# A change to a kernel

A Trainium2 kernel in raw Bass. Each change is traced through the code before it is run; then its result is given, and at the end why.

## The inputs

From the reference program:

~~~python
kernel_name = 'mk_flamingo_gated_d2_seqx_r4_c2dc47'
~~~

The reference program's inputs, by name, type and shape:

~~~text
x: float32 [8, 512, 256]
ctx_1024: float32 [8, 512, 256]
g_xattn: float32 [2]
g_ffn: float32 [2]
L0_xattn_igate_kernel: float32 [768, 4]
L0_xattn_igate_bias: float32 [4]
L0_xattn_fgate_kernel: float32 [768, 4]
L0_xattn_fgate_bias: float32 [4]
L0_xattn_outnorm_scale: float32 [256]
L0_ffn_W1: float32 [1024, 256]
L0_ffn_b1: float32 [1024]
L0_ffn_W2: float32 [256, 1024]
L0_ffn_b2: float32 [256]
L1_xattn_Wq: float32 [1024, 256]
L1_xattn_Wkv: float32 [2048, 256]
L1_xattn_W0: float32 [256, 1024]
L1_ffn_gate_w: float32 [256, 8]
L1_ffn_w1: float32 [8, 256, 512]
L1_ffn_w2: float32 [8, 512, 256]
~~~

## The kernel

This version passes the check below. Parts that the changes do not touch are left out, as marked.

~~~python
from contextlib import ExitStack
import concourse.bass as bass
from concourse import mybir
F32 = mybir.dt.float32
F32R = mybir.dt.float32r
BF16 = mybir.dt.bfloat16
U32 = mybir.dt.uint32
ALU = mybir.AluOpType
ACT = mybir.ActivationFunctionType
AX = mybir.AxisListType
P = 128
B, S, D = 8, 512, 256
NT = S // P
DC = D // P
TT = B * NT
H0, HD = 4, 64
F0 = 1024
H1 = 16
NE, FE = 8, 512
# ... lines 20 to 26 left out
HUGE = 1.0e30
class Steps:
    def __init__(self, eng, sem, per=0):
        self.eng, self.sem, self.per, self.base, self.n = eng, sem, per, 0, 0
    def begin(self, it):
        self.base, self.n = it * self.per, 0
    def __call__(self, ins):
        ins.then_inc(self.sem, 1)
        self.n += 1
        self.eng.wait_ge(self.sem, self.base + self.n)
    def end(self):
        assert self.n == self.per, (self.n, self.per)
def stand_alone(eng, k):
    eng.sem_inc(k.passed, 1)
# ... lines 41 to 48 left out
        self.xnT = sb("xnT", [P, DC, B * S])
        self.ident = sb("ident", [P, P])
        self.identb = sb("identb", [P, P], BF16)
        self.tg = sb("tanh_gates", [P, 4])
        self.neg_half = sb("neg_half", [P, 32])
# ... lines 54 to 62 left out
def load_phase(nc, k, d):
    ctx, sb, ps, sem = phase_scope(nc, "ld")
    with ctx:
        raw = sb("raw_gates", [P, 4])
        loaded, gates_in, blank, made = sem("loaded"), sem("gates_in"), sem("blank"), sem("made")
        with nc.Block() as block:
# ... lines 69 to 81 left out
            def _(pool):
                pool.memset(k.ident[:], 0.0).then_inc(blank, 1)
                pool.memset(k.identb[:], 0.0).then_inc(blank, 1)
                pool.memset(k.neg_half[:], -0.5).then_inc(blank, 1)
                pool.wait_ge(blank, 3)
                for m in (k.ident, k.identb):
                    pool.affine_select(out=m[:], in_=m[:], compare_op=ALU.not_equal, fill=1.0, base=0,
                                       pattern=[[-1, P]], channel_multiplier=1).then_inc(made, 1)
def norm_phase(nc, k, tag, rows=None, loads=None):
    ctx, sb, ps, sem = phase_scope(nc, tag)
    with ctx:
# ... lines 93 to 97 left out
        tp = [ps(f"turned{i}", [P, S]) for i in range(2 * DC)]
        v_step, rstd_ready, xn_ready = sem("v_step"), sem("rstd_ready"), sem("xn_ready")
        turned, copied = sem("turned"), sem("copied")
        with nc.Block() as block:
# ... lines 102 to 106 left out
            def _(dve):
                step = Steps(dve, v_step, 3)
                with dve.Fori(0, B // 2) as i:
                    for u in range(2):
                        b = 2 * i + u
                        step.begin(b)
                        for t in range(NT):
                            last = dve.bn_stats(stats[:, u, t, :], k.x[:, bass.ds(NT * b + t, 1), :])
                        step(last)
                        stand_alone(dve, k)
# ... lines 117 to 119 left out
                        step(dve.tensor_scalar(veps[:, u, :], mv[:, u, :, 1], EPS_LN, None, ALU.add))
                        step.end()
                        dve.wait_ge(rstd_ready, b + 1)
                        dve.wait_ge(turned, b + 1)
                        if rows is not None:
                            dve.wait_ge(copied, b + 1)
                        for t in range(NT):
                            last = dve.tensor_scalar(xn[:, u, t, :], k.x[:, bass.ds(NT * b + t, 1), :],
# ... lines 128 to 131 left out
            def _(pool):
                with pool.Fori(0, B // 2) as i:
                    for u in range(2):
                        b = 2 * i + u
                        pool.wait_ge(v_step, 3 * b + 3)
                        pool.tensor_tensor(rstd[:, u, :], veps[:, u, :], k.neg_half[:, 0:NT],
                                           ALU.pow).then_inc(rstd_ready, 1)
            @block.scalar
            def _(act):
                act.sem_inc(copied, 2)
                with act.Fori(0, B // 2) as i:
                    for u in range(2):
                        b = 2 * i + u
                        act.wait_ge(turned, b + 3)
                        if rows is not None:
                            act.activation(rows[:, bass.ds(NT * b, NT), :], xn[:, u, :, :], ACT.Copy)
                        for c in range(DC):
                            last = act.activation(k.xnT[:, c, bass.ds(S * b, S)], tp[2 * u + c][:], ACT.Copy)
                        last.then_inc(copied, 1)
            @block.tensor
            def _(pe):
                pe.sem_inc(turned, 2)
                with pe.Fori(0, B // 2) as i:
                    for u in range(2):
                        b = 2 * i + u
                        pe.wait_ge(xn_ready, b + 1)
                        pe.wait_ge(copied, b + 1)
                        for c in range(DC):
                            for t in range(NT):
                                last = pe.transpose(tp[2 * u + c][:, t * P:(t + 1) * P],
                                                    xn[:, u, t, c * P:(c + 1) * P], k.ident[:])
                        last.then_inc(turned, 1)
GP = P + B - 1
def mlstm_phase(nc, k, d):
    ctx, sb, ps, sem = phase_scope(nc, "ml")
    R = 32 * H0
    with ctx:
        acol = sb("a_cols", [P, NT, H0, 32])
        exp_nmax = sb("exp_negmax_cols", [P, NT, H0, 32])
        m_rows = sb("M_rows", [P, B, S])
        scale_row = sb("scale_row", [P, D])
        with ExitStack() as gctx:
            _gates(nc, k, d, gctx, acol, exp_nmax, m_rows, scale_row)
        kz = sb("k_padded", [P, 2, DC, 2, S])
        va = sb("v_and_ones", [P, 2, NT, H0, HD + 1])
        mr = sb("M_rows_of_batch", [P, 2, S])
        mb = sb("M_all_partitions", [P, 2, S])
        md = sb("M_diagonal", [P, 2, NT, P])
        dt = sb("D_T", [P, 2, NT, S])
        oT = sb("o_T", [HD + 1, H0, S])
        o = sb("o", [P, 2, NT, H0, HD + 1])
        sq = sb("squares", [P, NT * H0, HD])
        st = sb("head_stats", [P, 8, NT * H0])
        y = sb("y", [P, 2, NT, D])
        qk = [ps(f"qk{j}", [P, S]) for j in range(NT)]
        op = ps("o_psum", [P, S])
        tp = [ps(f"o_turned{i}", [P, NT, HD + 1]) for i in range(2)]
        m_in = [sem("m_in0"), sem("m_in1")]
        zeroed, kv_in = sem("zeroed"), [sem("kv_in0"), sem("kv_in1")]
        qk_ready = sem("qk_ready")
        c_done = sem("c_done")
        cv_done = sem("cv_done")
        mb_ready = sem("mb_ready")
        d_exp = sem("d_exp")
        masked = sem("masked")
        ot_ready = sem("ot_ready")
        t_done = sem("t_done")
        o_ready = sem("o_ready")
        v_step, sq_ready, rs_ready = sem("v_step"), sem("sq_ready"), sem("rs_ready")
        y_ready = sem("y_ready")
# ... lines 202 to 207 stand in the diff
                sp.wait_ge(zeroed, 2)
                with sp.Fori(0, B // 2) as i:
                    for u in range(2):
                        b = 2 * i + u
                        sp.wait_ge(cv_done, H0 * b + H0)
                        sp.wait_ge(mb_ready, H0 * b + H0)
                        for c in range(DC):
                            for half in range(2):
                                r = HD * half
                                sp.dma_start(kz[r:r + HD, u, c, half, :],
                                             d["ctxT"][c * P + r:c * P + r + HD, bass.ds(S * b, S)]).then_inc(kv_in[u], 16)
                        for h in range(H0):
                            r = 32 * h
                            sp.dma_start(mr[r:r + 1, u, :], m_rows[r:r + 1, bass.ds(b, 1), :].rearrange("p a s -> p (a s)")).then_inc(m_in[u], 16)
                        for j in range(NT):
                            src = d["ctx"][bass.ds(S * b + P * j, P), :].rearrange("p (h e) -> p h e", h=H0)
# ... lines 224 to 259 stand in the diff
                pool.sem_inc(masked, 1)
                pool.sem_inc(mb_ready, 2 * H0)
                huge = pool.to_reg(HUGE)
# ... lines 263 to 353 stand in the diff
                        step(dve.scalar_tensor_tensor(out=rows(0), in0=rows(0), scalar=0.0,
                                                      in1=exp_nmax[:, :, :, bass.ds(b, 1)].rearrange("p j h e -> p (j h e)"),
                                                      op0=ALU.add, op1=ALU.max))
                        step(dve.tensor_scalar(rows(0), rows(0), EPS_HEAD, None, ALU.add))
# ... lines 358 to 375 stand in the diff
    def sem(name):
        return ctx.enter_context(nc.semaphore(f"gate_{name}"))
    gk = sb("kernels", [P, 3 * DC, GP])
    gkc = sb("context_kernels", [P, DC, GP])
    bias = sb("bias", [P, 1])
    g = sb("preact", [P, S])
    e = sb("e", [P, S])
    lf = sb("log_f", [P, S])
    lfi = sb("log_f_on_i_rows", [P, S])
    zero = sb("zero", [P, S])
    cs = sb("cumsum", [P, S])
    a = sb("a", [P, S])
    m = sb("M", [P, S])
    r = sb("neg_max", [P, S])
    scale_in = sb("scale_in", [P, D])
    gp = ctx.enter_context(nc.psum_tensor("gate_psum", [P, S], F32))
    ap_ = ctx.enter_context(nc.psum_tensor("gate_a_turned", [P, S], F32))
    rp = ctx.enter_context(nc.psum_tensor("gate_r_turned", [P, S], F32))
    kernels_in, bias_in, scale_loaded = sem("kernels_in"), sem("bias_in"), sem("scale_loaded")
    summed, v_step, a_step, blank = sem("summed"), sem("v_step"), sem("a_step"), sem("blank")
    gates_done, moved, spread, turned, cols = (sem("gates_done"), sem("moved"), sem("spread"),
                                               sem("turned"), sem("cols"))
    with nc.Block() as block:
        @block.sync
        def _(sp):
            sp.dma_start(gk[:], d["gate_kernels"].rearrange("(c p) n -> p c n", p=P)).then_inc(kernels_in, 16)
            sp.dma_start(bias[:], d["gate_bias"]).then_inc(bias_in, 16)
            sp.dma_start(scale_in[:], d["outnorm_scale"].rearrange("(a n) -> a n", a=1).broadcast_to([P, D])).then_inc(scale_loaded, 16)
            sp.wait_ge(v_step, 3)
            sp.wait_ge(blank, 2)
            for h in range(H0):
                sp.dma_start(lfi[32 * h:32 * h + B, :], lf[32 * h + B:32 * h + 2 * B, :]).then_inc(moved, 16)
            sp.wait_ge(v_step, 6)
            for h in range(H0):
                sp.dma_start(m_rows[32 * h:32 * h + 1, :, :], m[32 * h:32 * h + B, :]).then_inc(spread, 16)
            sp.wait_ge(spread, 16 * H0)
        @block.gpsimd
        def _(pool):
            pool.memset(lfi[:], 0.0).then_inc(blank, 1)
            pool.memset(zero[:], 0.0).then_inc(blank, 1)
        @block.tensor
        def _(pe):
            pe.wait_ge(summed, 1)
            for b in range(B):
                for n in range(2 * DC):
                    c = n % DC
                    w = gk[:, c, :] if n < DC else gkc[:, c, :]
                    mv = k.xnT if n < DC else k.ctxT
                    last = pe.matmul(gp[:], w[:, B - 1 - b:B - 1 - b + P], mv[:, c, b * S:(b + 1) * S],
                                     start=(b == 0 and n == 0), stop=(b == B - 1 and n == 2 * DC - 1))
            last.then_inc(gates_done, 1)
            pe.wait_ge(v_step, 7)
            for t in range(NT):
                pe.transpose(ap_[:, t * P:(t + 1) * P], a[:, t * P:(t + 1) * P], k.ident[:])
                last = pe.transpose(rp[:, t * P:(t + 1) * P], r[:, t * P:(t + 1) * P], k.ident[:])
            last.then_inc(turned, 1)
        @block.scalar
        def _(act):
            act.wait_ge(bias_in, 16)
            act.wait_ge(gates_done, 1)
            act.activation(g[:], gp[:], ACT.Identity, bias=bias[:]).then_inc(a_step, 1)
            act.wait_ge(v_step, 1)
            act.activation(e[:], e[:], ACT.Exp, scale=-1.0).then_inc(a_step, 1)
            act.wait_ge(v_step, 2)
            act.activation(e[:], e[:], ACT.Ln).then_inc(a_step, 1)
            act.wait_ge(turned, 1)
            act.activation(exp_nmax[:].rearrange("p j h e -> p (j h e)"), rp[:], ACT.Exp)
        @block.vector
        def _(dve):
            dve.wait_ge(kernels_in, 16)
            dve.tensor_tensor(gkc[:], gk[:, DC:2 * DC, :], gk[:, 2 * DC:3 * DC, :], ALU.add).then_inc(summed, 1)
            dve.wait_ge(scale_loaded, 16)
            dve.tensor_scalar(scale_row[:], scale_in[:], k.tg[:, 0:1], None, ALU.mult)
            step = Steps(dve, v_step)
# ... lines 450 to 452 left out
            step(dve.tensor_scalar(e[:], e[:], 1.0, None, ALU.add))
# ... lines 454 to 456 left out
            step(dve.tensor_tensor_scan(cs[:], lfi[:], zero[:], 0.0, ALU.add, ALU.add))
# ... lines 458 to 461 left out
            dve.tensor_copy(acol[:].rearrange("p j h e -> p (j h e)"), ap_[:])
def bitnet_phase(nc, k, d):
    ctx, sb, ps, sem = phase_scope(nc, "bn")
    with ctx:
        w1q = sb("w1q", [P, DC, F0], BF16)
        w2q = sb("w2q", [P, F0 // P, D], BF16)
# ... lines 468 to 497 left out
        def each_batch(eng, before, body, after):
            before()
            body(0, True, False)
            with eng.Fori(1, LAST) as i:
                body(i, False, False)
            body(LAST, False, True)
            after()
        with nc.Block() as block:
            @block.vector
            def _(dve):
# ... lines 508 to 530 left out
                def scale_bias(b, t, first):
# ... lines 532 to 538 left out
                    dve.scalar_tensor_tensor(out=h[:, t, :], in0=hp[t % 2][:], scalar=col[:, 6, t:t + 1], in1=b1[:],
                                             op0=ALU.mult, op1=ALU.add).then_inc(h_ready, 1)
# ... lines 541 to 549 left out
                def add_out(b, n, t):
                    dve.wait_ge(biased, b + 1)
                    dve.wait_ge(mm2, n + 1)
                    xt = k.x[:, bass.ds(n, 1), :].rearrange("p a e -> p (a e)")
                    dve.scalar_tensor_tensor(out=xt, in0=op[t % 2][:], scalar=hcol[:, 3, t:t + 1], in1=xt,
                                             op0=ALU.mult, op1=ALU.add).then_inc(x_done, 1)
                def before():
                    dve.memset(round_col[:], ROUND).then_inc(const, 1)
                    q_stats(0)
                    q_shift(0)
                    q_scale(0)
                def body(b, first, last):
                    for t in range(NT):
                        n = NT * b + t
                        if not first:
                            add_out(b - 1, n - 4, t)
                        scale_bias(b, t, first)
                        if not (first and t == 0):
                            hidden_scale(n - 1, (t - 1) % NT)
                        if not last:
                            if t == 0:
                                q_stats(b + 1)
                            if t == 1:
                                q_shift(b + 1)
                            if t == 2:
                                dve.wait_ge(mm1, n + 1)
                                q_scale(b + 1)
                def after():
                    hidden_scale(TT - 1, NT - 1)
                    for t in range(NT):
                        add_out(LAST, NT * LAST + t, t)
                each_batch(dve, before, body, after)
            @block.gpsimd
            def _(pool):
# ... lines 584 to 588 left out
                def add_bias(b):
                    pool.wait_ge(normed, b + 1)
                    stand_alone(pool, k)
                    xs = k.x[:, bass.ds(NT * b, NT), :]
                    pool.tensor_tensor(xs, xs, b2[:], ALU.add).then_inc(biased, 1)
# ... lines 594 to 604 left out
                def hidden_round(n, t, early):
# ... lines 606 to 609 left out
                    pool.tensor_scalar(q2[:, t % 2, :], h[:, t, :], -ROUND, 1.0, ALU.add, ALU.mult).then_inc(q2_ready, 1)
                def before():
                    q_rstd(0)
                    add_bias(0)
                    q_round(0, True)
                def body(b, first, last):
                    for t in range(NT):
                        n = NT * b + t
                        if not (first and t == 0):
                            hidden_round(n - 1, (t - 1) % NT, first and t < 3)
                        if not last:
                            if t == 0:
                                q_rstd(b + 1)
                            if t == 1:
                                add_bias(b + 1)
                            if t == 2:
                                q_round(b + 1, False)
                def after():
                    hidden_round(TT - 1, NT - 1, False)
                each_batch(pool, before, body, after)
            @block.tensor
            def _(pe):
# ... lines 632 to 647 left out
                def turn(n, t, early):
                    pe.wait_ge(q2_ready, n + 1)
                    if not early:
                        pe.wait_ge(hT_ready, n)
                    for c in range(KF):
                        last = pe.transpose(hTp[:, c, :], q2[:, t % 2, c * P:(c + 1) * P], k.identb[:])
                    last.then_inc(turned2, 1)
# ... lines 655 to 662 left out
                def body(b, first, last):
                    for t in range(NT):
                        n = NT * b + t
                        first_product(b, t, first)
                        if not (first and t < 3):
                            second_product(n - 3, (t - 3) % NT, first)
                        if not (first and t < 2):
                            turn(n - 2, (t - 2) % NT, first and t == 2)
                def after():
                    second_product(TT - 3, NT - 3, False)
                    turn(TT - 2, NT - 2, False)
                    second_product(TT - 2, NT - 2, False)
                    turn(TT - 1, NT - 1, False)
                    second_product(TT - 1, NT - 1, False)
                each_batch(pe, lambda: None, body, after)
            @block.scalar
            def _(act):
                def copy_qT(b):
                    act.wait_ge(turned1, b + 1)
                    act.activation(qT[:], qTp[:], ACT.Copy).then_inc(qT_ready, 1)
# ... lines 683 to 691 left out
                def do_scale(n, t):
                    act.wait_ge(vb, 4 * n + 4)
                    act.activation(h[:, t, :], h[:, t, :], ACT.Identity, scale=hcol[:, 2, t:t + 1],
                                   bias=round_col[:]).then_inc(scaled, 1)
                def copy_hT(n, t, early):
# ... lines 697 to 699 left out
                    act.activation(hT[:, t % 2, :, :], hTp[:], ACT.Copy).then_inc(hT_ready, 1)
                def body(b, first, last):
                    for t in range(NT):
                        n = NT * b + t
                        if t == 0:
                            copy_qT(b)
                        do_gelu(n, t)
                        if not (first and t == 0):
                            do_scale(n - 1, (t - 1) % NT)
                        if not (first and t < 2):
                            copy_hT(n - 2, (t - 2) % NT, first)
                        if not last and t == 1:
                            act.wait_ge(turned1, b + 1)
                            normalize(b + 1)
                def after():
                    do_scale(TT - 1, NT - 1)
                    copy_hT(TT - 2, NT - 2, False)
                    copy_hT(TT - 1, NT - 1, False)
                each_batch(act, lambda: normalize(0), body, after)
def _ternary_weights(nc, k, d, ctx, w1q, w2q, b1, b2, wcol):
# ... lines 720 to 725 left out
    part = sb("abs_sums", [P, 2])
# ... lines 727 to 731 left out
    w_in, b_in, v_step, totals = [sem("w1_in"), sem("w2_in")], sem("b_in"), sem("v_step"), sem("totals")
    with nc.Block() as block:
        @block.sync
        def _(sp):
# ... lines 736 to 739 left out
            sp.dma_start(b1[:], d["b1"].rearrange("(a n) -> a n", a=1).broadcast_to([P, F0])).then_inc(b_in, 16)
            sp.dma_start(b2_in[:], d["b2"].rearrange("(a n) -> a n", a=1).broadcast_to([P, D])).then_inc(b_in, 16)
            sp.wait_ge(b_in, 32)
        @block.tensor
        def _(pe):
            pe.wait_ge(v_step, 3)
            pe.matmul(total[:], ones[:], part[:], start=True, stop=True).then_inc(totals, 1)
# ... lines 747 to 766 left out
def attention_phase(nc, k, d):
    ctx, sb, ps, sem = phase_scope(nc, "at")
    PAIRS = H1 // 2
    NSTEP = B * PAIRS
    TI = 2 * NT
    with ctx:
# ... lines 773 to 781 left out
        oT = sb("o_T", [P, S])
# ... lines 783 to 787 left out
        tp = [ps(f"turned{i}", [P, NT, P]) for i in range(2)]
# ... lines 789 to 797 left out
        av, o_copied, w0_done, x_added = sem("av"), sem("o_copied"), sem("w0_done"), sem("x_added")
# ... lines 799 to 807 left out
        with nc.Block() as block:
            @block.sync
            def _(sp):
# ... lines 811 to 825 left out
                def before():
                    for n in range(2):
                        load_qkv(n, n)
                        load_w0(n, n)
                    k_again(0, 0)
                    sp.wait_ge(v_psum, 1)
                    load_qkv(2, 0)
                def body(s, u, first, last):
                    if last:
                        return
                    k_again(s + 1, 1 - u)
                    sp.wait_ge(v_psum, s + 2)
                    load_qkv(s + 3, 1 - u)
                    if not first:
                        sp.wait_ge(w0_done, s)
                        load_w0(s + 1, 1 - u)
                steps(sp, before, body, lambda: (sp.wait_ge(wqkv_in[0], 16 * (NSTEP // 2 + 1)),
                                                 sp.wait_ge(wqkv_in[1], 16 * (NSTEP // 2 + 1))))
            @block.tensor
            def _(pe):
                def project(s, u, part, bank, done):
                    at = bass.ds(S * (s // PAIRS), S)
# ... lines 848 to 883 left out
                def turn(s, i, first):
                    pe.wait_ge(normed, TI * s + i + 1)
                    if not (first and i < 2):
                        pe.wait_ge((even_copied, odd_copied)[i % 2], NT * s + i // 2)
                    for j in range(NT):
                        last = pe.transpose(tp[i % 2][:, j, :], pr[:, i % 4, j * P:(j + 1) * P], k.ident[:])
                    last.then_inc(turned, 1)
                def weigh_v(s, u):
# ... lines 892 to 894 left out
                    pe.wait_ge(x_added, s + 1)
# ... lines 896 to 908 left out
                def before():
                    project_q(0, 0, True)
                    project_k(0, 0, True)
                    project_v(0, 0)
                    turn_v(0)
                def body(s, u, first, last):
# ... lines 915 to 934 left out
                def after():
                    for i in range(TI - 3, TI):
                        turn(NSTEP - 1, i, False)
                    weigh_v(NSTEP - 1, 1)
                    output(NSTEP - 1, 1)
                steps(pe, before, body, after)
            @block.scalar
            def _(act):
# ... lines 943 to 953 left out
                def copy_turned(s, u, i):
                    act.wait_ge(turned, TI * s + i + 1)
                    m = i % NT
                    act.activation(pT[:, u, i // NT, :, m * P:(m + 1) * P], tp[i % 2][:], ACT.Copy).then_inc(even_copied, 1)
                def copy_vT(s):
                    act.wait_ge(v_psum, s + 1)
                    act.activation(vT[:], jp[0][:], ACT.Copy).then_inc(vT_sb, 1)
                def copy_o(s):
                    act.wait_ge(av, s + 1)
                    act.activation(oT[:], op[:], ACT.Copy).then_inc(o_copied, 1)
                def before():
                    hi(0, 0, q_psum, 0, qs, q_hi, HD ** -0.5)
                    hi(0, 0, k_psum, 1, kh, k_hi, 1.0)
                    copy_vT(0)
                def body(s, u, first, last):
# ... lines 969 to 984 left out
                def after():
                    copy_turned(NSTEP - 1, 1, TI - 2)
                    copy_o(NSTEP - 1)
                steps(act, before, body, after)
            @block.vector
            def _(dve):
# ... lines 991 to 1004 left out
                def copy_turned(s, u, i):
                    dve.wait_ge(turned, TI * s + i + 1)
                    m = i % NT
                    dve.tensor_copy(pT[:, u, i // NT, :, m * P:(m + 1) * P], tp[i % 2][:]).then_inc(odd_copied, 1)
# ... lines 1009 to 1013 left out
                def add_out(s):
                    dve.wait_ge(w0_done, s + 1)
                    for m in range(2):
                        xs = k.x[:, bass.ds(NT * (s // PAIRS) + 2 * m, 2), :]
                        bank = (wp, op)[m][:].rearrange("p (t e) -> p t e", t=2)
                        last = dve.scalar_tensor_tensor(out=xs, in0=bank, scalar=k.tg[:, 2:3], in1=xs,
                                                        op0=ALU.mult, op1=ALU.add)
                    last.then_inc(x_added, 1)
                    dve.wait_ge(x_added, s + 2)
                def before():
                    dve.sem_inc(x_added, 1)
                    lo(0, 0, q_psum, q_hi, 0, qs, qs, True, q_lo, HD ** -0.5)
                    lo(0, 0, k_psum, k_hi, 1, kh, kl, False, k_lo, 1.0)
                    copy_v(0, 0, True)
                def body(s, u, first, last):
# ... lines 1029 to 1048 left out
                def after():
                    invert(NSTEP - 1, TI - 1)
                    copy_turned(NSTEP - 1, 1, TI - 3)
                    copy_turned(NSTEP - 1, 1, TI - 1)
                    add_out(NSTEP - 1)
                steps(dve, before, body, after)
            @block.gpsimd
            def _(pool):
# ... lines 1057 to 1061 left out
                def body(s, u, first, last):
                    for i in range(TI):
                        if i > 0:
                            divide(s, i - 1)
                        elif not first:
                            divide(s - 1, TI - 1)
                steps(pool, lambda: None, body, lambda: divide(NSTEP - 1, TI - 1))
CAP = B * S + P
NBLK = 2 * B * S // P + NE - 1
class Routes:
    def __init__(self, nc, ctx):
# ... lines 1073 to 1080 left out
        self.w_in = ctx.enter_context(nc.semaphore("expert_weights_in"))
        self.expert_in = nc.dram_tensor("expert_in", (NE * CAP, D), F32, kind="Internal").ap()
        self.expert_out = nc.dram_tensor("expert_out", (NBLK * P, D), F32, kind="Internal").ap()
def router_phase(nc, k, d, ro, rows):
    ctx, sb, ps, sem = phase_scope(nc, "ro")
    ET = NE * TT
    with ctx:
# ... lines 1088 to 1103 left out
        both = sb("both_masks", [P, NE, TT], BF16)
# ... lines 1105 to 1115 left out
        tp = ps("turned", [P, TT, NE])
        rp = ps("rank_psum", [P, ET])
        cp = ps("count_psum", [P, ET])
        gw_in, logits, copied, turned, made, v_step, exd = (sem("gw_in"), sem("logits_done"), sem("copied"),
                                                            sem("turned"), sem("made"), sem("v_step"), sem("exp_done"))
        counted, scattered, padded, rows_ready, pads_ready = (sem("counted"), sem("scattered"), sem("padded"),
                                                              sem("rows_ready"), sem("pads_ready"))
        with nc.Block() as block:
            @block.sync
            def _(sp):
# ... lines 1126 to 1128 left out
                for e in range(NE):
                    at = sp.value_load(pad[0:1, e:e + 1], min_val=0, max_val=NE * CAP - P)
                    sp.dma_start(ro.expert_in[bass.ds(at, P), :], zrow[:]).then_inc(padded, 16)
                sp.wait_ge(padded, 16 * NE)
            @block.gpsimd
            def _(pool):
                f = dict(allow_small_or_imprecise_dtypes=True)
                pool.iota(ids[:], [[1, NE]], base=0, channel_multiplier=0, **f).then_inc(made, 1)
                pool.iota(region[:], [[CAP, NE]], base=0, channel_multiplier=0, **f).then_inc(made, 1)
                pool.iota(blocks[:], [[1, NBLK + 1]], base=0, channel_multiplier=0, **f).then_inc(made, 1)
# ... lines 1139 to 1145 left out
                pool.affine_select(out=tri[:], in_=tri[:], compare_op=ALU.is_gt, fill=0.0, base=0,
                                   pattern=[[1, P]], channel_multiplier=-1).then_inc(made, 1)
                pool.wait_ge(rows_ready, 1)
                for t in range(TT):
                    for n in range(2):
                        pool.indirect_dma_start(ro.expert_in, bass.IndirectOffsetOnAxis(ap=in_row[:, n, t:t + 1], axis=0),
                                                rows[:, t, :], None).then_inc(scattered, 16)
# ... lines 1153 to 1159 left out
            def _(pe):
# ... lines 1161 to 1172 left out
                pe.wait_ge(v_step, 12)
# ... lines 1174 to 1177 left out
            def _(act):
                for b in range(B):
# ... lines 1180 to 1182 left out
                    act.activation(lT[:, b % 2, :], lp[b % 2][0:NE, :], ACT.Copy).then_inc(copied, 1)
                act.wait_ge(v_step, 4)
                act.activation(ex[:, 0, :], ex[:, 0, :], ACT.Exp).then_inc(exd, 1)
            @block.vector
            def _(dve):
                step = Steps(dve, v_step)
                dve.wait_ge(turned, B)
# ... lines 1190 to 1253 left out
def experts_phase(nc, k, d, ro):
    ctx, sb, ps, sem = phase_scope(nc, "ex")
    XB = 4
    with ctx:
        xr = sb("rows", [P, XB, D])
# ... lines 1259 to 1262 left out
        tp = ps("rows_turned", [P, DC, P])
# ... lines 1264 to 1279 left out
        with nc.Block() as block:
            @block.sync
            def _(sp):
                def load(j, m):
                    at = sp.value_load(ro.block_row[0:1, bass.ds(j, 1)], min_val=0, max_val=NE * CAP - P)
                    sp.dma_start(xr[:, m, :], ro.expert_in[bass.ds(at, P), :]).then_inc(x_in[m], 16)
                def body(j, m, first, last):
                    if first:
                        for n in range(XB):
                            load(n, n)
                        return
                    if not isinstance(j, int):
                        sp.wait_ge(x_turned, j)
                        load(j - 1 + XB, (m - 1) % XB)
                    store(j - 1, (m - 1) % 2)
                    if last:
                        store(j, m % 2)
                        sp.wait_ge(y_out[0], 16 * (L // 2 + 1))
                        sp.wait_ge(y_out[1], 16 * (L // 2))
                        sp.wait_ge(x_in[3], 16 * (L // XB + 1))
                def store(j, u):
                    sp.wait_ge(y_copied, j + 3)
                    sp.dma_start(ro.expert_out[bass.ds(P * j, P), :], y[:, u, :]).then_inc(y_out[u], 16)
                blocks(sp, body)
            @block.tensor
            def _(pe):
# ... lines 1306 to 1337 left out
                def body(j, m, first, last):
                    u = m % 2
                    if first:
                        pe.wait_ge(ro.w_in, 32)
                        turn_rows(0, 0, True)
                    else:
                        turn_hidden(j - 1, 1 - u)
                    first_product(j, u, isinstance(j, int) and j < 2)
                    if not last:
                        turn_rows(j + 1, (m + 1) % XB, False)
                    if not first:
                        second_product(j - 1, 1 - u)
                    if last:
                        turn_hidden(j, u)
                        second_product(j, u)
                blocks(pe, body)
            @block.scalar
            def _(act):
                def copy_rows(j, u):
                    act.wait_ge(x_turned, j + 1)
                    act.activation(xT[:, u, :, :], tp[:], ACT.Copy).then_inc(xT_ready, 1)
                def body(j, m, first, last):
                    u = m % 2
                    if first:
                        copy_rows(0, 0)
                    act.wait_ge(h_done, j + 1)
                    act.activation(h[:, u, :], hp[u][:], ACT.Silu).then_inc(silu, 1)
                    if not last:
                        copy_rows(j + 1, 1 - u)
                blocks(act, body)
            @block.vector
            def _(dve):
# ... lines 1370 to 1375 left out
                def body(j, m, first, last):
                    u = m % 2
                    if first:
                        dve.sem_inc(hT_ready, 1)
                        dve.sem_inc(y_copied, 2)
                    else:
                        copy_hidden(j - 1, 1 - u)
                        if not (isinstance(j, int) and j < 3):
                            dve.wait_ge(y_out[1 - u], 16 * ((j - 1) // 2))
                        copy_y(j - 1, 1 - u)
                    if last:
                        copy_hidden(j, u)
                        dve.wait_ge(y_out[u], 16 * (j // 2))
                        copy_y(j, u)
                blocks(dve, body)
def combine_phase(nc, k, d, ro):
    ctx, sb, ps, sem = phase_scope(nc, "co")
    RING = 8
    with ctx:
# ... lines 1395 to 1398 left out
        with nc.Block() as block:
# ... lines 1400 to 1408 left out
            def _(dve):
                for n in range(2 * TT):
# ... lines 1411 to 1414 left out
                    dve.scalar_tensor_tensor(out=k.x[:, t, :], in0=g[:, n % RING, :], scalar=ro.weight[:, n % 2, t:t + 1],
                                             in1=k.x[:, t, :], op0=ALU.mult, op1=ALU.add).then_inc(added, 1)
            @block.sync
            def _(sp):
# ... lines 1419 to 1421 left out
                sp.wait_ge(stored, 16 * B)
def store_phase(nc, k, d):
    ctx, sb, ps, sem = phase_scope(nc, "st")
# ... lines 1425 to 1431 left out
def build(nc, d, phases="abcd"):
    with ExitStack() as ctx:
# ... lines 1434 to 1443 left out
        if "d" in phases:
            ro = Routes(nc, ctx)
            rows = k.ctxT[:].rearrange("p c n -> p (c n)").rearrange("p (t e) -> p t e", t=TT)
# ... lines 1447 to 1492 left out
~~~

## The check

Each version is built for the chip and then run in the instruction-level simulator with its race detector on. The run must end, and the outputs must be finite and agree with the reference within bounds. A version can fail by a data race, a semaphore race, a deadlock, NaN or inf, wrong values, a read of memory that it has not written, or a refusal by the build. The simulator fills memory that was never written with NaN and refuses most reads of bytes that still belong to an earlier tile.

## Change 1, to the kernel above

~~~diff
--- before.py
+++ after.py
@@ -202,6 +202,14 @@
         x_added = sem("x_added")
         p_step = sem("p_step")
         vsteps = 12
+        def each_batch(eng, before, body, after):
+            before()
+            body(0, 0, True, False)
+            with eng.Fori(0, (B - 2) // 2) as i:
+                body(2 * i + 1, 1, False, False)
+                body(2 * i + 2, 0, False, False)
+            body(B - 1, 1, False, True)
+            after()
         with nc.Block() as block:
             @block.sync
             def _(sp):
@@ -224,36 +232,32 @@
                             sp.dma_start(va[:, u, j, :, 0:HD], src).then_inc(kv_in[u], 16)
             @block.tensor
             def _(pe):
-                pe.sem_inc(cv_done, 2 * H0)
-                with pe.Fori(0, B // 2) as i:
-                    for u in range(2):
-                        b = 2 * i + u
-                        pe.wait_ge(kv_in[u], 16 * 8 * (i + 1))
-                        def turn(h):
-                            n = H0 * b + h
-                            pe.wait_ge(ot_ready, n + 2)
-                            pe.wait_ge(o_ready, n + 1)
-                            for j in range(NT):
-                                last = pe.transpose(tp[h % 2][:, j, :], oT[:, h, j * P:(j + 1) * P],
-                                                    k.ident[0:HD + 1, 0:HD + 1])
-                            last.then_inc(t_done, 1)
-                        for h in range(H0):
-                            n = H0 * b + h
-                            for j in range(NT):
-                                w = S - P * j
-                                pe.matmul(qk[j][:, 0:w], kz[:, u, h // 2, h % 2, j * P:(j + 1) * P],
-                                          k.xnT[:, h // 2, bass.ds(S * b + P * j, w)],
-                                          start=True, stop=True).then_inc(qk_ready, 1)
-                            if h > 0:
-                                turn(h - 1)
-                            pe.wait_ge(ot_ready, n + 1)
-                            for j in range(NT):
-                                w = S - P * j
-                                pe.wait_ge(c_done, NT * n + j + 1)
-                                last = pe.matmul(op[0:HD + 1, j * P:S], va[:, u, j, h, :],
-                                                 dt[:, h % 2, j, 0:w], start=(j == 0), stop=(j == NT - 1))
-                            last.then_inc(cv_done, 1)
-                        turn(H0 - 1)
+                def turn(n, h):
+                    pe.wait_ge(ot_ready, n + 2)
+                    pe.wait_ge(o_ready, n + 1)
+                    for j in range(NT):
+                        last = pe.transpose(tp[h % 2][:, j, :], oT[:, h, j * P:(j + 1) * P],
+                                            k.ident[0:HD + 1, 0:HD + 1])
+                    last.then_inc(t_done, 1)
+                def body(b, u, first, last_batch):
+                    pe.wait_ge(kv_in[u], 16 * 8 * (b // 2 + 1))
+                    for h in range(H0):
+                        n = H0 * b + h
+                        for j in range(NT):
+                            w = S - P * j
+                            pe.matmul(qk[j][:, 0:w], kz[:, u, h // 2, h % 2, j * P:(j + 1) * P],
+                                      k.xnT[:, h // 2, bass.ds(S * b + P * j, w)],
+                                      start=True, stop=True).then_inc(qk_ready, 1)
+                        if not (first and h == 0):
+                            turn(n - 1, (h - 1) % H0)
+                        pe.wait_ge(ot_ready, n + 1)
+                        for j in range(NT):
+                            w = S - P * j
+                            pe.wait_ge(c_done, NT * n + j + 1)
+                            last = pe.matmul(op[0:HD + 1, j * P:S], va[:, u, j, h, :],
+                                             dt[:, h % 2, j, 0:w], start=(j == 0), stop=(j == NT - 1))
+                        last.then_inc(cv_done, 1)
+                each_batch(pe, lambda: pe.sem_inc(cv_done, 2 * H0), body, lambda: turn(H0 * B - 1, H0 - 1))
             @block.gpsimd
             def _(pool):
                 pool.sem_inc(x_added, 2)
@@ -263,91 +267,103 @@
                 pool.memset(kz[:], 0.0).then_inc(zeroed, 1)
                 pool.memset(va[:, :, :, :, HD:HD + 1], 1.0).then_inc(zeroed, 1)
                 step = Steps(pool, p_step, 1)
-                with pool.Fori(0, B // 2) as i:
-                    for u in range(2):
-                        b = 2 * i + u
-                        for h in range(H0):
-                            n = H0 * b + h
-                            pool.wait_ge(d_exp, n + 1)
-                            pool.wait_ge(masked, n + 1)
-                            pool.wait_ge(m_in[u], 16 * H0 * (i + 1))
-                            stand_alone(pool, k)
-                            pool.partition_broadcast(mb[:, h % 2, :], mr[32 * h:32 * h + 1, u, :], P).then_inc(mb_ready, 1)
-                            pool.wait_ge(mb_ready, 2 * H0 + n + 1)
-                            stand_alone(pool, k)
-                            pool.affine_select(out=md[:, h % 2, :, :],
-                                               in_=mb[:, h % 2, :].rearrange("p (j s) -> p j s", j=NT),
-                                               compare_op=ALU.is_ge, fill=huge, base=0,
-                                               pattern=[[0, NT], [1, P]], channel_multiplier=-1).then_inc(masked, 1)
-                        step.begin(b)
-                        pool.wait_ge(v_step, vsteps * b + 11)
-                        pool.tensor_tensor(st[:, 6, :], st[:, 4, :], k.neg_half[:, 0:NT * H0], ALU.pow).then_inc(rs_ready, 1)
-                        pool.wait_ge(y_ready, b + 3)
-                        row = scale_row[:].unsqueeze(1).broadcast_to([P, NT, D])
-                        step(pool.tensor_tensor(y[:, u, :, :], y[:, u, :, :], row, ALU.mult))
-                        stand_alone(pool, k)
-                        xs = k.x[:, bass.ds(NT * b, NT), :]
-                        pool.tensor_tensor(xs, xs, y[:, u, :, :], ALU.add).then_inc(x_added, 1)
-                        step.end()
-                        pool.wait_ge(x_added, b + 3)
+                def spread_m(b, u, h):
+                    n = H0 * b + h
+                    pool.wait_ge(d_exp, n + 1)
+                    pool.wait_ge(masked, n + 1)
+                    pool.wait_ge(m_in[u], 16 * H0 * (b // 2 + 1))
+                    stand_alone(pool, k)
+                    pool.partition_broadcast(mb[:, h % 2, :], mr[32 * h:32 * h + 1, u, :], P).then_inc(mb_ready, 1)
+                    pool.wait_ge(mb_ready, 2 * H0 + n + 1)
+                    stand_alone(pool, k)
+                    pool.affine_select(out=md[:, h % 2, :, :],
+                                       in_=mb[:, h % 2, :].rearrange("p (j s) -> p j s", j=NT),
+                                       compare_op=ALU.is_ge, fill=huge, base=0,
+                                       pattern=[[0, NT], [1, P]], channel_multiplier=-1).then_inc(masked, 1)
+                def inverse_deviation(b):
+                    pool.wait_ge(v_step, vsteps * b + 11)
+                    pool.tensor_tensor(st[:, 6, :], st[:, 4, :], k.neg_half[:, 0:NT * H0], ALU.pow).then_inc(rs_ready, 1)
+                def add_out(b, u):
+                    step.begin(b)
+                    pool.wait_ge(y_ready, b + 3)
+                    row = scale_row[:].unsqueeze(1).broadcast_to([P, NT, D])
+                    step(pool.tensor_tensor(y[:, u, :, :], y[:, u, :, :], row, ALU.mult))
+                    stand_alone(pool, k)
+                    xs = k.x[:, bass.ds(NT * b, NT), :]
+                    pool.tensor_tensor(xs, xs, y[:, u, :, :], ALU.add).then_inc(x_added, 1)
+                    step.end()
+                def before():
+                    for h in range(H0):
+                        spread_m(0, 0, h)
+                def body(b, u, first, last):
+                    for h in range(H0):
+                        if h == 2 and not first:
+                            inverse_deviation(b - 1)
+                        if h == 3 and not first:
+                            add_out(b - 1, 1 - u)
+                        if not last:
+                            spread_m(b + 1, 1 - u, h)
+                def after():
+                    inverse_deviation(B - 1)
+                    add_out(B - 1, 1)
+                each_batch(pool, before, body, after)
             @block.scalar
             def _(act):
                 act.sem_inc(ot_ready, 1)
                 act.sem_inc(o_ready, 2)
                 act.sem_inc(d_exp, 2)
-                with act.Fori(0, B // 2) as i:
-                    for u in range(2):
-                        b = 2 * i + u
-                        def decay(h):
-                            n = H0 * b + h
-                            act.wait_ge(masked, n + 2)
-                            act.wait_ge(cv_done, 2 * H0 + n - 1)
-                            for j in range(NT):
-                                at = acol[:, j, h, bass.ds(b, 1)]
-                                last = act.activation(dt[:, h % 2, j, 0:P], md[:, h % 2, j, :], ACT.Exp,
-                                                      bias=at, scale=-1.0)
-                                if j + 1 < NT:
-                                    act.activation(dt[:, h % 2, j, P:S - P * j], mb[:, h % 2, P * (j + 1):S], ACT.Exp,
-                                                   bias=at, scale=-1.0)
-                            last.then_inc(d_exp, 1)
-                        def out_copies(h):
-                            n = H0 * b + h
-                            act.wait_ge(cv_done, 2 * H0 + n + 1)
-                            act.activation(oT[:, h, :], op[0:HD + 1, :], ACT.Copy).then_inc(ot_ready, 1)
-                            act.wait_ge(t_done, n + 1)
-                            if h == 0:
-                                act.wait_ge(y_ready, b + 1)
-                            act.activation(o[:, u, :, h, :], tp[h % 2][:], ACT.Copy).then_inc(o_ready, 1)
-                        decay(0)
-                        decay(1)
-                        for h in range(H0):
-                            out_copies(h)
-                            if h + 2 < H0:
-                                decay(h + 2)
-                        act.wait_ge(v_step, vsteps * b + 7)
-                        act.activation(sq[:], o[:, u, :, :, 0:HD].rearrange("p j h e -> p (j h) e"),
-                                       ACT.Square).then_inc(sq_ready, 1)
+                def decay(b, h):
+                    n = H0 * b + h
+                    act.wait_ge(masked, n + 2)
+                    act.wait_ge(cv_done, 2 * H0 + n - 1)
+                    for j in range(NT):
+                        at = acol[:, j, h, bass.ds(b, 1)]
+                        last = act.activation(dt[:, h % 2, j, 0:P], md[:, h % 2, j, :], ACT.Exp,
+                                              bias=at, scale=-1.0)
+                        if j + 1 < NT:
+                            act.activation(dt[:, h % 2, j, P:S - P * j], mb[:, h % 2, P * (j + 1):S], ACT.Exp,
+                                           bias=at, scale=-1.0)
+                    last.then_inc(d_exp, 1)
+                def body(b, u, first, last):
+                    for h in range(H0):
+                        n = H0 * b + h
+                        act.wait_ge(cv_done, 2 * H0 + n + 1)
+                        act.activation(oT[:, h, :], op[0:HD + 1, :], ACT.Copy).then_inc(ot_ready, 1)
+                        if h + 2 < H0:
+                            decay(b, h + 2)
+                        elif not last:
+                            decay(b + 1, h + 2 - H0)
+                        act.wait_ge(t_done, n + 1)
+                        if h == 0:
+                            act.wait_ge(y_ready, b + 1)
+                        act.activation(o[:, u, :, h, :], tp[h % 2][:], ACT.Copy).then_inc(o_ready, 1)
+                        if h == 1 and not first:
+                            squares(b - 1, 1 - u)
+                def squares(b, u):
+                    act.wait_ge(v_step, vsteps * b + 7)
+                    act.activation(sq[:], o[:, u, :, :, 0:HD].rearrange("p j h e -> p (j h) e"),
+                                   ACT.Square).then_inc(sq_ready, 1)
+                each_batch(act, lambda: (decay(0, 0), decay(0, 1)), body, lambda: squares(B - 1, 1))
             @block.vector
             def _(dve):
                 dve.sem_inc(y_ready, 2)
                 step = Steps(dve, v_step, vsteps)
-                with dve.Fori(0, B // 2) as i:
-                    for u in range(2):
-                        b = 2 * i + u
-                        for h in range(H0):
-                            n = H0 * b + h
-                            dve.wait_ge(d_exp, n + 3)
-                            for j in range(NT):
-                                w = S - P * j
-                                dve.wait_ge(qk_ready, NT * n + j + 1)
-                                dve.scalar_tensor_tensor(out=dt[:, h % 2, j, 0:w], in0=qk[j][:, 0:w], scalar=HD ** -0.5,
-                                                         in1=dt[:, h % 2, j, 0:w], op0=ALU.mult,
-                                                         op1=ALU.mult).then_inc(c_done, 1)
+                def weigh(b, h):
+                    n = H0 * b + h
+                    dve.wait_ge(d_exp, n + 3)
+                    for j in range(NT):
+                        w = S - P * j
+                        dve.wait_ge(qk_ready, NT * n + j + 1)
+                        dve.scalar_tensor_tensor(out=dt[:, h % 2, j, 0:w], in0=qk[j][:, 0:w], scalar=HD ** -0.5,
+                                                 in1=dt[:, h % 2, j, 0:w], op0=ALU.mult,
+                                                 op1=ALU.mult).then_inc(c_done, 1)
+                def head_norm(b, u, part):
+                    ov = o[:, u, :, :, 0:HD].rearrange("p j h e -> p (j h) e")
+                    rows = lambda n: st[:, n, :]
+                    wide = lambda n: st[:, n, :].unsqueeze(2).broadcast_to([P, NT * H0, HD])
+                    if part == 0:
                         step.begin(b)
                         dve.wait_ge(o_ready, 2 + H0 * b + H0)
-                        ov = o[:, u, :, :, 0:HD].rearrange("p j h e -> p (j h) e")
-                        rows = lambda n: st[:, n, :]
-                        wide = lambda n: st[:, n, :].unsqueeze(2).broadcast_to([P, NT * H0, HD])
                         sums = o[:, u, :, :, HD].rearrange("p j h -> p (j h)")
                         step(dve.scalar_tensor_tensor(out=rows(0), in0=sums, scalar=-1.0, in1=sums,
                                                       op0=ALU.mult, op1=ALU.max))
@@ -358,18 +374,30 @@
                         step(dve.reciprocal(rows(1), rows(0)))
                         step(dve.tensor_reduce(rows(2), ov, AX.X, ALU.add))
                         step(dve.tensor_scalar(rows(2), rows(2), 1.0 / HD, None, ALU.mult))
+                    if part == 1:
                         step(dve.tensor_tensor(ov, ov, wide(2), ALU.subtract))
                         step(dve.tensor_tensor(rows(3), rows(1), rows(1), ALU.mult))
+                    if part == 2:
                         dve.wait_ge(sq_ready, b + 1)
                         step(dve.tensor_reduce(rows(4), sq[:], AX.X, ALU.add))
                         step(dve.tensor_tensor(rows(4), rows(4), rows(3), ALU.mult))
                         step(dve.tensor_scalar(rows(4), rows(4), 1.0 / HD, EPS_HEAD, ALU.mult, ALU.add))
+                    if part == 3:
                         dve.wait_ge(rs_ready, b + 1)
                         step(dve.tensor_tensor(rows(5), rows(1), rows(6), ALU.mult))
                         dve.wait_ge(x_added, b + 1)
                         dve.tensor_tensor(y[:, u, :, :].rearrange("p j (h e) -> p (j h) e", h=H0), ov, wide(5),
                                           ALU.mult).then_inc(y_ready, 1)
                         step.end()
+                def body(b, u, first, last):
+                    for h in range(H0):
+                        weigh(b, h)
+                        if not first:
+                            head_norm(b - 1, 1 - u, h)
+                def after():
+                    for part in range(4):
+                        head_norm(B - 1, 1, part)
+                each_batch(dve, lambda: None, body, after)
 def _gates(nc, k, d, ctx, acol, exp_nmax, m_rows, scale_row):
     def sb(name, shape, dt=F32):
         return ctx.enter_context(nc.sbuf_tensor(f"gate_{name}", shape, dt))
~~~

### Trace

1. The hunks, with n = 4b + h.
- Hunk 1 adds `each_batch`: batch 0 and batch 7 are unrolled, and `Fori(0, 3)` runs the batches between.
- Hunk 2 (PE): the turn of head 3 moves behind the next batch's first `qk` matmuls. It touches `tp`, `oT`, `kv_in`, `ot_ready`, `o_ready`, `t_done`.
- Hunk 3, Pool: `spread_m` runs one batch ahead, `inverse_deviation` and `add_out` one batch behind. `pool.wait_ge(x_added, b + 3)` is removed.
- Hunk 3, ACT: `decay` for n + 2 sits between the `oT` copy and the `o` copy, and crosses batches. `squares` lags one batch.
- Hunks 3 and 4, DVE: the head norm splits into four parts, interleaved with `weigh` of the next batch.
- No buffer, bank, shape or operand form is new.

2. Indices. For i = 0, 1, 2 the loop gives (b, u) = (1,1), (2,0), (3,1), (4,0), (5,1), (6,0), so u = b % 2 throughout. The lagging and leading calls pass `1 - u`, and the tails pass (7, 1). The largest index is `decay(b + 1, ...)` at b = 6, which gives `bass.ds(7, 1)`, inside 32 columns. The `kv_in[u]` targets are 128 for b = 0, 1, 256 for b = 2, 3 and 512 for b = 7, matching 8 DMAs of 16 per batch. `b // 2` on a loop value is the form of `s // PAIRS` in the attention phase.

3. Semaphore values after event m, from the presets: `ot_ready` m + 2, `o_ready` m + 3, `d_exp` m + 3, `masked` m + 2, `cv_done` m + 9, `mb_ready` m + 9, `y_ready` b + 3, `x_added` b + 3.

4. Step counts. Part 0 holds steps 1 to 6 (two of them in lines 354 to 357), part 1 holds 7 and 8, part 2 holds 9 to 11, and part 3 holds 12, which equals `vsteps`. All four parts of one batch are emitted in the same `body` or in `after`, so `begin` and `end` pair up. `vsteps * b + 7` is the subtraction, and `+ 11` is the variance row.

5. Can the start lock? SP loads batches 0 and 1 on presets (targets 4 and 8, preset 8), after `zeroed`. Spreads 0 and 1 need `d_exp` 1 and 2, met by the preset. Spreads 2 and 3 need decays 0 and 1, which are ACT's `before` and need `masked` 2, 3 and `cv_done` 7, 8. PE issues qk 0, skips the turn, and waits `c_done` 1 to 4 from `weigh(0, 0)`, which needs `d_exp` 3. Every one of these arrives.

6. Can a middle batch lock? Take b = 1.
- PE: qk 4, then `turn(3, 3)` with `ot_ready` 5 (oT copy 3) and `o_ready` 4 (o copy 1).
- ACT at n = 3: oT copy, then decay 5 with `masked` 7. Spread 5 comes in Pool's body 0 and needs decay 3 and `m_in[1]` 64. Then `t_done` 4, then o copy 3.
- DVE: weigh 4 needs decay 4, issued at n = 2. Part 0 of batch 0 needs `o_ready` 6, which is o copy 3. Weigh 5 and part 1 follow.
- ACT at n = 5: decay 7 needs spread 7 from Pool's body 0. o copy 5 needs turn 5, which follows cv 5 and qk 6. `squares(0)` needs `v_step` 7, from part 1, which depends on no ACT work past decay 5 and o copy 3.
- DVE: weigh 6 needs decay 6, issued at n = 4. Part 2 needs `sq_ready` 1.
- Pool: spreads 8 and 9 need decays 6 and 7 and `m_in[0]` 128. SP issues batch 2 at `cv_done` 12 (cv 3) and `mb_ready` 12. Then `inverse_deviation(0)` at `v_step` 11, spread 10 after decay 8 (ACT n = 6, needing spread 8), `add_out(0)` at `y_ready` 3, and spread 11 after decay 9.
- DVE part 3 comes after weigh 7 and needs only `rs_ready` 1 and `x_added` 1.
None of these waits closes a cycle.

7. The tail. ACT issues no decay at n = 30 or 31, so `d_exp` ends at 34, which is weigh 31's target. `turn(31, 3)` needs `ot_ready` 33 and `o_ready` 32. Part 0 of batch 7 needs 34, which is o copy 31. `squares(7)` needs `v_step` 91, the pow needs 95, and `add_out(7)` needs `y_ready` 10. All are reached.

8. PSUM. The Trainium skill page "PSUM — Partial Sum Buffer" makes any two engines on one bank and quadrant an error, and states that matmuls complete in program order and that ScalarE's queue is FIFO.
- qk n + 1 into `qk[j]` follows the cv matmul that waited `c_done` 4n + j + 1.
- `op` is rewritten after `ot_ready` n + 1 and read after `cv_done` 8 + n + 1.
- `tp[h % 2]` is rewritten after `o_ready` n + 1, which is o copy n − 2.
- Could turn n overlap ACT's read of the other `tp`? It waits for oT copy n, which stands behind o copy n − 1 in ACT's queue. ACT reads `tp` next only after `t_done` n + 1.

9. Is a two-slot buffer overwritten by the early work?
- `dt`: decay n + 2 waits `cv_done` 8 + n + 1, which is cv n, its last reader.
- `mb` and `md`: spread n waits `d_exp` n + 1 (decay n − 2) and `masked` n + 1. The `d_exp` increment sits on the j = 3 activation, the last one of the decay.
- `mr[u]`: refilled for b + 2 at `mb_ready` 4b + 12, the fourth broadcast of b. Until then `m_in[u]` cannot pass its target.
- `oT[:, h]`: copy n follows ACT's wait for `t_done` n, beyond turn n − 4.

10. The lagging norm.
- `o[:, u]` of batch b is first rewritten after `y_ready` b + 1, the y product of b − 2. That product follows DVE's wait on `sq_ready`, so `squares(b − 2)` has also finished.
- `sq` is rewritten at `v_step` 12b + 7, past the previous reduction at step 12(b − 1) + 9.
- `st[:, 6]` is rewritten at 12b + 11, past its reader at step 12b.
- `st[:, 4]` is rewritten after the earlier `dve.wait_ge(rs_ready, b + 1)`.

11. What did the removed `x_added` wait guard? Pool's cores are not ordered between consecutive instructions, according to the Trainium skill page "GPSIMD Engine Reference". The x add reads `y[:, u]` and writes tiles 4b to 4b + 3 of `k.x`. Its successor on Pool, a broadcast into `mb` or the pow into `st[:, 6]`, touches neither. DVE's next write of `y[:, u]` waits `x_added` b + 3 through `dve.wait_ge(x_added, b + 1)` at batch b + 2, and Pool's next product on that slot waits `y_ready` after it. The last add now has no wait inside the block. What the block's exit does is not printed, so no fault is read from it. The printed `_gates` hands `acol` across a block exit with no semaphore at all.

12. Weighing. No cycle, miscount or unordered access was found, and the arithmetic per batch is unchanged. The riskiest new access is the early `decay(b + 1, h + 2 - H0)` writing `dt`, closed by `act.wait_ge(cv_done, 2 * H0 + n - 1)`. The remaining doubts are the unwaited last x add and register use in the loop bodies, neither decidable from the printed lines. The version should pass.

Verdict before the run: it passes the check (chance of passing: 85 in 100).

### Result

The version failed with a data race.

~~~text
RaceCondition: Serialization hazard (Pool instruction with Q7 core 4 reading SBUF partitions 64-79 then Pool instruction with Q7 core 0 reading SBUF partitions 64-79): the earlier instruction is Pool instruction #49 and engine Pool is only synchronized with Pool instructions through #47 when the current instruction issues; two Q7 cores both reading, or both writing, the same 16 SBUF partitions at the same time can corrupt data and hang the Pool engine (seen on trn2 hardware). Make the Pool engine wait for the earlier instruction's completion before it issues the current one.
Earlier instruction:
I-1276 :  PL TensorTensor wait:S[ml_v_step]>=R[Pool_tmp_1273] out=[dt.float32@ml_head_stats_set+96:[[128, 128], [1, 16]]] in=[dt.float32@ml_head_stats_set+64:[[128, 128], [1, 16]], dt.float32@neg_half_set:[[32, 128], [1, 16]]] op=AluOpType.pow  update:S[ml_rs_ready]++1
Current instruction:
I-1283 :  PL PartitionBroadcast out=[dt.float32@ml_M_all_partitions_set:[[1024, 128], [1, 512]]] in=[dt.float32@ml_M_rows_of_batch_set+65536:[[1024, 1], [1, 512]]] isa_opcode=240 verify=True op_name=PartitionBroadcast _channels=128  update:S[ml_mb_ready]++1
~~~

## Trying a fix

The message's #49 is the pow of `inverse_deviation`; the current instruction is the broadcast of `spread_m` at h = 2. Offset 65536 over rows of 1024 is partition 64, so its core 0 reads partitions 64-79, which core 4 of the pow also reads. The change places this spread directly after the pow, while `masked` n + 1 covers only the preceding select. The message puts synchronization at #47. The old order waited `y_ready` after the pow. Step 11 compared written buffers and overlooked these source reads. The slip recurs at h = 3: the x add's core 6 and the broadcast's core 0 both read partitions 96-111, and the change removed the `x_added` wait. Pool must await both completions; waits at the two producers preserve the new order.

~~~diff
--- before.py
+++ after.py
@@ -284,4 +284,5 @@
                     pool.wait_ge(v_step, vsteps * b + 11)
                     pool.tensor_tensor(st[:, 6, :], st[:, 4, :], k.neg_half[:, 0:NT * H0], ALU.pow).then_inc(rs_ready, 1)
+                    pool.wait_ge(rs_ready, b + 1)
                 def add_out(b, u):
                     step.begin(b)
@@ -292,4 +293,5 @@
                     xs = k.x[:, bass.ds(NT * b, NT), :]
                     pool.tensor_tensor(xs, xs, y[:, u, :, :], ALU.add).then_inc(x_added, 1)
+                    pool.wait_ge(x_added, b + 3)
                     step.end()
                 def before():
~~~

The pow of batch b brings `rs_ready` to b + 1, and the x add brings `x_added` from its preset 2 to b + 3, so both targets are exact. Each wait depends only on a Pool instruction already issued and adds no deadlock cycle. `stand_alone` still precedes the broadcasts. The remaining risk is a later race hidden by this first stop, or register pressure from two more loop-dependent targets; both look smaller than the fault cured. Chance of passing: 87 in 100.

The patched version passed the check.

The pass confirms that the two waits together clear the message. The message itself shows that the pow's completion must be awaited. No run tried the `rs_ready` wait alone, so that the x add's completion must be awaited too rests on the same rule applied to the printed code. The patched version was not run on a chip. It cures the fault, giving up the overlap of the pow or x add with the next Pool work. The waits also run at b = 7 and in `after`, where no broadcast follows.

## Why change 1 failed

The simulator's message gives the rule: two Q7 cores must not both read, or both write, the same 16 partitions at once, whatever the tensors. Before the change, `pool.wait_ge(y_ready, b + 3)` followed the pow and could pass only after DVE's wait on `rs_ready`. `pool.wait_ge(x_added, b + 3)` kept the next batch's h = 0 broadcast behind the add. That broadcast starts at partition 0, so its core 0 reads no partitions of another core of the add; the change put the h = 3 broadcast, which starts at partition 96, behind the add instead. The message reports corruption and hangs seen on trn2.

The trace in hindsight. No step asked whether the pow has finished when its new successor on Pool issues. Step 6 wrote the order "`inverse_deviation(0)` at `v_step` 11, spread 10", but tested it only for deadlock. Step 11 cited the missing order between Q7 cores, then judged the add's successor by "touches neither", assuming that only shared bytes matter. The code hinted otherwise: the original had a completion wait on the previous Pool instruction before every broadcast after the first (`masked` n + 1, or for h = 0 the `x_added` b + 3 that ended the batch before), although the x add shares no tensor with `mb` or `mr`. The successors that step 11 named are right: for b = 1 to 6 the add is followed by the h = 3 broadcast, and at b = 7 the add of batch 6 is followed by the pow. Step 12's "No cycle, miscount or unordered access was found" therefore missed the pow, and likely the add, which no run tested alone. Its choice of the early `decay` as the riskiest new access was wrong: the patched version passes with that access unchanged. Its list of remaining doubts left this hazard out: it named only the last x add, which no Pool instruction follows in this block, and register use.

To carry over. When Pool work is reordered, look at every two Pool instructions that no completion wait orders. Where different Q7 cores of the two, counted from each operand's start partition, would both read or both write the same 16 partitions, the later instruction must wait for the earlier one's completion, even if the two share no tensor. A same-engine wait on Pool may be needed for partitions rather than bytes, and moving an instruction can make one needed.
